# Ordering the Pool engine's padding fills of `e2` and `xr` before their readers in the hand-synchronised gather and cross-layer pipeline

A Trainium2 kernel in raw Bass, reviewed for correctness before it was run.

## The reference

~~~python
import numpy as np
import jax
import jax.numpy as jnp
def _softmax(x, axis=-1):
    return jax.nn.softmax(x, axis=axis)
def _gelu(x):
    return jax.nn.gelu(x, approximate=True)
def _silu(x):
    return jax.nn.silu(x)
def _sigmoid(x):
    return jax.nn.sigmoid(x)
def _layernorm(x, axis=-1, eps=1e-05):
    m = jnp.mean(x, axis=axis, keepdims=True)
    v = jnp.var(x, axis=axis, keepdims=True)
    return (x - m) / jnp.sqrt(v + eps)
def _scatter_add(tgt, idx, src, axis=0):
    return tgt.at[idx].add(src)
def _segment_sum(src, seg, n):
    return jax.ops.segment_sum(src, seg, n)
kernel_name = 'mk_dlrm_tower_d1_rec_r8_be330f'
def setup_inputs(seed: int=0):
    np.random.seed(seed)
    _w = jnp.asarray
    def _rec_inputs():
        import jax
        import jax.numpy as jnp
        _tk = jax.random.key(seed)
        dense_ctx = jax.random.normal(jax.random.fold_in(_tk, 190), (512, 16), jnp.float32)
        ids = jnp.stack([jax.random.randint(jax.random.fold_in(_tk, 200 + f), (512,), 0, v, jnp.int32) for f, v in enumerate([1250, 1250, 125000, 1250, 1000, 1000, 12500, 1250, 12500, 125000, 125000, 1250, 12500, 1250, 12500, 1000, 12500, 1250, 1250, 12500, 1250, 1250, 1000, 125000, 12500, 1250, 1250, 12500, 1000, 125000, 125000, 125000, 1000, 1250, 125000, 125000, 12500, 12500, 12500])], axis=1)
        tbl_0 = 0.05 * jax.random.normal(jax.random.fold_in(_tk, 500 + 0), (1250, 16), jnp.float32)
        tbl_1 = 0.05 * jax.random.normal(jax.random.fold_in(_tk, 500 + 1), (1250, 16), jnp.float32)
        tbl_2 = 0.05 * jax.random.normal(jax.random.fold_in(_tk, 500 + 2), (125000, 16), jnp.float32)
        tbl_3 = 0.05 * jax.random.normal(jax.random.fold_in(_tk, 500 + 3), (1250, 16), jnp.float32)
        tbl_4 = 0.05 * jax.random.normal(jax.random.fold_in(_tk, 500 + 4), (1000, 16), jnp.float32)
        tbl_5 = 0.05 * jax.random.normal(jax.random.fold_in(_tk, 500 + 5), (1000, 16), jnp.float32)
        tbl_6 = 0.05 * jax.random.normal(jax.random.fold_in(_tk, 500 + 6), (12500, 16), jnp.float32)
        tbl_7 = 0.05 * jax.random.normal(jax.random.fold_in(_tk, 500 + 7), (1250, 16), jnp.float32)
        tbl_8 = 0.05 * jax.random.normal(jax.random.fold_in(_tk, 500 + 8), (12500, 16), jnp.float32)
        tbl_9 = 0.05 * jax.random.normal(jax.random.fold_in(_tk, 500 + 9), (125000, 16), jnp.float32)
        tbl_10 = 0.05 * jax.random.normal(jax.random.fold_in(_tk, 500 + 10), (125000, 16), jnp.float32)
        tbl_11 = 0.05 * jax.random.normal(jax.random.fold_in(_tk, 500 + 11), (1250, 16), jnp.float32)
        tbl_12 = 0.05 * jax.random.normal(jax.random.fold_in(_tk, 500 + 12), (12500, 16), jnp.float32)
        tbl_13 = 0.05 * jax.random.normal(jax.random.fold_in(_tk, 500 + 13), (1250, 16), jnp.float32)
        tbl_14 = 0.05 * jax.random.normal(jax.random.fold_in(_tk, 500 + 14), (12500, 16), jnp.float32)
        tbl_15 = 0.05 * jax.random.normal(jax.random.fold_in(_tk, 500 + 15), (1000, 16), jnp.float32)
        tbl_16 = 0.05 * jax.random.normal(jax.random.fold_in(_tk, 500 + 16), (12500, 16), jnp.float32)
        tbl_17 = 0.05 * jax.random.normal(jax.random.fold_in(_tk, 500 + 17), (1250, 16), jnp.float32)
        tbl_18 = 0.05 * jax.random.normal(jax.random.fold_in(_tk, 500 + 18), (1250, 16), jnp.float32)
        tbl_19 = 0.05 * jax.random.normal(jax.random.fold_in(_tk, 500 + 19), (12500, 16), jnp.float32)
        tbl_20 = 0.05 * jax.random.normal(jax.random.fold_in(_tk, 500 + 20), (1250, 16), jnp.float32)
        tbl_21 = 0.05 * jax.random.normal(jax.random.fold_in(_tk, 500 + 21), (1250, 16), jnp.float32)
        tbl_22 = 0.05 * jax.random.normal(jax.random.fold_in(_tk, 500 + 22), (1000, 16), jnp.float32)
        tbl_23 = 0.05 * jax.random.normal(jax.random.fold_in(_tk, 500 + 23), (125000, 16), jnp.float32)
        tbl_24 = 0.05 * jax.random.normal(jax.random.fold_in(_tk, 500 + 24), (12500, 16), jnp.float32)
        tbl_25 = 0.05 * jax.random.normal(jax.random.fold_in(_tk, 500 + 25), (1250, 16), jnp.float32)
        tbl_26 = 0.05 * jax.random.normal(jax.random.fold_in(_tk, 500 + 26), (1250, 16), jnp.float32)
        tbl_27 = 0.05 * jax.random.normal(jax.random.fold_in(_tk, 500 + 27), (12500, 16), jnp.float32)
        tbl_28 = 0.05 * jax.random.normal(jax.random.fold_in(_tk, 500 + 28), (1000, 16), jnp.float32)
        tbl_29 = 0.05 * jax.random.normal(jax.random.fold_in(_tk, 500 + 29), (125000, 16), jnp.float32)
        tbl_30 = 0.05 * jax.random.normal(jax.random.fold_in(_tk, 500 + 30), (125000, 16), jnp.float32)
        tbl_31 = 0.05 * jax.random.normal(jax.random.fold_in(_tk, 500 + 31), (125000, 16), jnp.float32)
        tbl_32 = 0.05 * jax.random.normal(jax.random.fold_in(_tk, 500 + 32), (1000, 16), jnp.float32)
        tbl_33 = 0.05 * jax.random.normal(jax.random.fold_in(_tk, 500 + 33), (1250, 16), jnp.float32)
        tbl_34 = 0.05 * jax.random.normal(jax.random.fold_in(_tk, 500 + 34), (125000, 16), jnp.float32)
        tbl_35 = 0.05 * jax.random.normal(jax.random.fold_in(_tk, 500 + 35), (125000, 16), jnp.float32)
        tbl_36 = 0.05 * jax.random.normal(jax.random.fold_in(_tk, 500 + 36), (12500, 16), jnp.float32)
        tbl_37 = 0.05 * jax.random.normal(jax.random.fold_in(_tk, 500 + 37), (12500, 16), jnp.float32)
        tbl_38 = 0.05 * jax.random.normal(jax.random.fold_in(_tk, 500 + 38), (12500, 16), jnp.float32)
        _rk = jax.random.fold_in(_tk, 7)
        W_top1 = 0.05 * jax.random.normal(jax.random.fold_in(_tk, 801), (400, 512), jnp.float32)
        W_top2 = 0.0441942 * jax.random.normal(jax.random.fold_in(_tk, 802), (512, 256), jnp.float32)
        W_top3 = 0.0625 * jax.random.normal(jax.random.fold_in(_tk, 803), (256, 1), jnp.float32)
        b_top1 = jnp.zeros((512,), jnp.float32)
        b_top2 = jnp.zeros((256,), jnp.float32)
        return (dense_ctx, ids, tbl_0, tbl_1, tbl_2, tbl_3, tbl_4, tbl_5, tbl_6, tbl_7, tbl_8, tbl_9, tbl_10, tbl_11, tbl_12, tbl_13, tbl_14, tbl_15, tbl_16, tbl_17, tbl_18, tbl_19, tbl_20, tbl_21, tbl_22, tbl_23, tbl_24, tbl_25, tbl_26, tbl_27, tbl_28, tbl_29, tbl_30, tbl_31, tbl_32, tbl_33, tbl_34, tbl_35, tbl_36, tbl_37, tbl_38, W_top1, b_top1, W_top2, b_top2, W_top3)
    dense_ctx, ids, tbl_0, tbl_1, tbl_2, tbl_3, tbl_4, tbl_5, tbl_6, tbl_7, tbl_8, tbl_9, tbl_10, tbl_11, tbl_12, tbl_13, tbl_14, tbl_15, tbl_16, tbl_17, tbl_18, tbl_19, tbl_20, tbl_21, tbl_22, tbl_23, tbl_24, tbl_25, tbl_26, tbl_27, tbl_28, tbl_29, tbl_30, tbl_31, tbl_32, tbl_33, tbl_34, tbl_35, tbl_36, tbl_37, tbl_38, W_top1, b_top1, W_top2, b_top2, W_top3 = _rec_inputs()
    def _L0_rec_setup():
        import jax, jax.numpy as jnp
        import numpy as np
        B, F0, D = (256, 39, 16)
        CROSS = [128, 128, 128]
        key = jax.random.key(seed)
        k0, k1, k2, k3 = jax.random.split(key, 4)
        inputs = jax.random.normal(k0, (B, F0, D), dtype=jnp.float32)
        f0 = jax.random.normal(k1, (F0 * F0, CROSS[0]), dtype=jnp.float32) * 0.05
        f1 = jax.random.normal(k2, (CROSS[0] * F0, CROSS[1]), dtype=jnp.float32) * 0.05
        f2 = jax.random.normal(k3, (CROSS[1] * F0, CROSS[2]), dtype=jnp.float32) * 0.05
        return {'inputs': inputs, 'f0': f0, 'f1': f1, 'f2': f2}
    _L0_rec_all = _L0_rec_setup()
    _L0_rec_in = {k: v for k, v in _L0_rec_all.items() if k in ('f0', 'f1', 'f2')}
    del _L0_rec_all
    return {'dense_ctx': dense_ctx, 'ids': ids, 'tbl_0': tbl_0, 'tbl_1': tbl_1, 'tbl_2': tbl_2, 'tbl_3': tbl_3, 'tbl_4': tbl_4, 'tbl_5': tbl_5, 'tbl_6': tbl_6, 'tbl_7': tbl_7, 'tbl_8': tbl_8, 'tbl_9': tbl_9, 'tbl_10': tbl_10, 'tbl_11': tbl_11, 'tbl_12': tbl_12, 'tbl_13': tbl_13, 'tbl_14': tbl_14, 'tbl_15': tbl_15, 'tbl_16': tbl_16, 'tbl_17': tbl_17, 'tbl_18': tbl_18, 'tbl_19': tbl_19, 'tbl_20': tbl_20, 'tbl_21': tbl_21, 'tbl_22': tbl_22, 'tbl_23': tbl_23, 'tbl_24': tbl_24, 'tbl_25': tbl_25, 'tbl_26': tbl_26, 'tbl_27': tbl_27, 'tbl_28': tbl_28, 'tbl_29': tbl_29, 'tbl_30': tbl_30, 'tbl_31': tbl_31, 'tbl_32': tbl_32, 'tbl_33': tbl_33, 'tbl_34': tbl_34, 'tbl_35': tbl_35, 'tbl_36': tbl_36, 'tbl_37': tbl_37, 'tbl_38': tbl_38, 'W_top1': W_top1, 'b_top1': b_top1, 'W_top2': W_top2, 'b_top2': b_top2, 'W_top3': W_top3, 'L0_rec_f0': _L0_rec_in['f0'], 'L0_rec_f1': _L0_rec_in['f1'], 'L0_rec_f2': _L0_rec_in['f2']}
def reference(dense_ctx, ids, tbl_0, tbl_1, tbl_2, tbl_3, tbl_4, tbl_5, tbl_6, tbl_7, tbl_8, tbl_9, tbl_10, tbl_11, tbl_12, tbl_13, tbl_14, tbl_15, tbl_16, tbl_17, tbl_18, tbl_19, tbl_20, tbl_21, tbl_22, tbl_23, tbl_24, tbl_25, tbl_26, tbl_27, tbl_28, tbl_29, tbl_30, tbl_31, tbl_32, tbl_33, tbl_34, tbl_35, tbl_36, tbl_37, tbl_38, W_top1, b_top1, W_top2, b_top2, W_top3, L0_rec_f0, L0_rec_f1, L0_rec_f2):
    import jax
    import jax.numpy as jnp
    def _L0_rec_ref(inputs, f0, f1, f2):
        import jax, jax.numpy as jnp
        import numpy as np
        B, F0, D = (256, 39, 16)
        CROSS = [128, 128, 128]
        filters = [f0, f1, f2]
        x0 = inputs
        xk = inputs
        outs = []
        for W in filters:
            b, f, d = x0.shape
            g = xk.shape[1]
            z = jnp.einsum('bfd,bgd->bfgd', x0, xk).reshape(b, f * g, d)
            cur = jnp.einsum('bpd,pm->bmd', z, W)
            outs.append(cur)
            xk = cur
        result = jnp.concatenate(outs, axis=1)
        return jnp.sum(result, axis=-1)
    e = jnp.stack([tbl_0[ids[:, 0]], tbl_1[ids[:, 1]], tbl_2[ids[:, 2]], tbl_3[ids[:, 3]], tbl_4[ids[:, 4]], tbl_5[ids[:, 5]], tbl_6[ids[:, 6]], tbl_7[ids[:, 7]], tbl_8[ids[:, 8]], tbl_9[ids[:, 9]], tbl_10[ids[:, 10]], tbl_11[ids[:, 11]], tbl_12[ids[:, 12]], tbl_13[ids[:, 13]], tbl_14[ids[:, 14]], tbl_15[ids[:, 15]], tbl_16[ids[:, 16]], tbl_17[ids[:, 17]], tbl_18[ids[:, 18]], tbl_19[ids[:, 19]], tbl_20[ids[:, 20]], tbl_21[ids[:, 21]], tbl_22[ids[:, 22]], tbl_23[ids[:, 23]], tbl_24[ids[:, 24]], tbl_25[ids[:, 25]], tbl_26[ids[:, 26]], tbl_27[ids[:, 27]], tbl_28[ids[:, 28]], tbl_29[ids[:, 29]], tbl_30[ids[:, 30]], tbl_31[ids[:, 31]], tbl_32[ids[:, 32]], tbl_33[ids[:, 33]], tbl_34[ids[:, 34]], tbl_35[ids[:, 35]], tbl_36[ids[:, 36]], tbl_37[ids[:, 37]], tbl_38[ids[:, 38]]], axis=1)
    z = _L0_rec_ref(e, L0_rec_f0, L0_rec_f1, L0_rec_f2)
    z = z.reshape(z.shape[0], -1)
    h = jnp.concatenate([z, dense_ctx], axis=1)
    h = jnp.maximum(h @ W_top1 + b_top1, 0.0)
    h = jnp.maximum(h @ W_top2 + b_top2, 0.0)
    y = h @ W_top3
    return y
_drawn_inputs = setup_inputs
def setup_inputs(seed=0):
    import zlib
    import numpy as np
    out = dict(_drawn_inputs(seed))
    spreads = {'b_top1': (0.0, 0.599), 'b_top2': (0.0, 0.28)}
    factors = {'tbl_0': 4.515,
     'tbl_1': 5.243,
     'tbl_2': 4.574,
     'tbl_3': 4.603,
     'tbl_4': 4.798,
     'tbl_5': 5.076,
     'tbl_6': 4.436,
     'tbl_7': 4.767,
     'tbl_8': 5.235,
     'tbl_9': 4.362,
     'tbl_10': 5.098,
     'tbl_11': 4.538,
     'tbl_12': 4.389,
     'tbl_13': 4.455,
     'tbl_14': 4.898,
     'tbl_15': 4.639,
     'tbl_16': 5.266,
     'tbl_17': 5.144,
     'tbl_18': 5.23,
     'tbl_19': 5.447,
     'tbl_20': 5.055,
     'tbl_21': 4.843,
     'tbl_22': 4.649,
     'tbl_23': 4.821,
     'tbl_24': 4.794,
     'tbl_25': 4.652,
     'tbl_26': 4.886,
     'tbl_27': 5.057,
     'tbl_28': 4.917,
     'tbl_29': 4.853,
     'tbl_30': 5.17,
     'tbl_31': 4.585,
     'tbl_32': 4.836,
     'tbl_33': 4.614,
     'tbl_34': 4.977,
     'tbl_35': 4.569,
     'tbl_36': 4.833,
     'tbl_37': 5.114,
     'tbl_38': 5.095,
     'L0_rec_f1': 5.146,
     'L0_rec_f2': 8.0}
    for name, (base, spread) in spreads.items():
        noise = np.random.default_rng([zlib.crc32(name.encode()), seed]).standard_normal(out[name].shape)
        drawn = base * np.exp(spread * noise) if base else spread * noise
        out[name] = jnp.asarray(drawn.astype(out[name].dtype))
    for name, factor in factors.items():
        out[name] = (out[name] * factor).astype(out[name].dtype)
    return out
~~~

## The kernel before

This version failed with a data race:

~~~text
RaceCondition: Single-core race (core 0)
READ(e2) without proper synchronization with prior op WRITE(e2) which is Pool instruction #5, but this READ is only synchronized with Pool instructions through #4.
Prior Instruction I-86 :  PL Memset out=[dt.float32@e2_set+39:[[1648, 128], [103, 16], [1, 25]]] mode=Const constant=0 
Current Instruction I-2921 :  PE Matmult wait:S[e2_done]>=1 out=[dt.float32@b_ps_set:[[1024, 103], [1, 128]]] in=[dt.float32@ident_set:[[128, 128], [1, 128]], dt.float32@e2_set:[[1648, 128], [1, 103]]] start_tensor_calc=True stop_tensor_calc=True is_transpose=True tile_size=(128, 128) tile_position=(0, 0) 
~~~

~~~python
from contextlib import ExitStack
import concourse.bass as bass
from concourse import mybir
ALU = mybir.AluOpType
ACT = mybir.ActivationFunctionType
AX = mybir.AxisListType
F32 = mybir.dt.float32
F32R = mybir.dt.float32r
I32 = mybir.dt.int32
U32 = mybir.dt.uint32
P = 128
NF = 39
D = 16
B = 512
H = 128
B8 = P // D
GT = 4
NG = B // (B8 * GT)
TG = P // (B8 * GT)
NTURN = NG // TG
GROWS = GT * P
LO = 64
KX = LO + NF
KREP = 3
NPAIR = KREP * NF
NJ = 7
NK = (NF + 1) // 2
LASTP = (NK - KREP * (NJ - 1)) * NF
FQ = 4
NQ = (NF + FQ - 1) // FQ
ACT_Q = [0, 2, 4, 5, 7, 9]
DVE_Q = [1, 3, 6, 8]
NSLOT = sum(min(FQ, NF - FQ * q) for q in ACT_Q)
HALF = (NSLOT + 1) // 2
NT = 4
F1 = NF + 1
HID1, HID2 = 512, 256
ND = 16
C_ID, C_MASK, C_SEL = 0, P, P + B8
C_SELX = C_SEL + (NJ + 1) * NPAIR
NC_CONST = C_SELX + F1
def fields(q):
    return range(FQ * q, min(FQ * q + FQ, NF))
def build(nc, ids, tables, consts, w0a, w0b, w1, w2, dense_t, wt1, bt1, wt2, bt2, wt3, out):
    with ExitStack() as ctx:
        def sb(name, shape, dt=F32):
            return ctx.enter_context(nc.sbuf_tensor(name, shape, dt))
        def ps(name, shape):
            return ctx.enter_context(nc.psum_tensor(name, shape, F32))
        def sem(name):
            return ctx.enter_context(nc.semaphore(name))
        t_ps = ps("t_ps", [P, NT, 512])
        b_ps = ps("b_ps", [P, 2, 512])
        cur0_ps = ps("cur0_ps", [P, 512])
        misc_ps = ps("misc_ps", [P, 512])
        s_ps = misc_ps[:, 0:F1 * B8]
        xr_ps = misc_ps[:, F1 * B8:F1 * B8 + GT * F1]
        w1hi = sb("w1hi", [P, NF * H], F32R)
        w1lo = sb("w1lo", [P, NF * H], F32R)
        w2_sb = sb("w2_sb", [P, NF, H])
        s_sb = sb("s_sb", [P, F1, P])
        w1_stage = s_sb[:, 0:NF, :].rearrange("p f m -> p (f m)")
        prod = sb("prod", [P, 2, NSLOT, H])
        stage = prod[:, :, :, :].rearrange("p a s m -> p (a s m)")
        c_stage = stage[:, 0:NC_CONST]
        w0a_st = stage[:, NC_CONST:NC_CONST + NJ * H]
        w0b_st = stage[:, NC_CONST + NJ * H:NC_CONST + 2 * NJ * H]
        ident = sb("ident", [P, P])
        mask = sb("mask", [P, B8])
        sel = sb("sel", [P, NC_CONST - C_SEL], F32R)
        selx = sel[0:KX, C_SELX - C_SEL:C_SELX - C_SEL + F1]
        w0s = sb("w0s", [P, NJ * H])
        idx = sb("idx", [P, NF], I32)
        e_sb = sb("e_sb", [P, NF, D])
        e2 = sb("e2", [P, D, KX])
        xt = sb("xt", [P, TG * GROWS], F32R)
        xs = sb("xs", [P, GROWS], F32R)
        a3 = sb("a3", [P, GROWS])
        z = sb("z", [P, 2, GROWS])
        chi = sb("chi", [P, GROWS], F32R)
        clo = sb("clo", [P, GROWS], F32R)
        xr = sb("xr", [P, GT, F1])
        xbd = sb("xbd", [P, 2, F1, B8])
        cur1 = sb("cur1", [P, 2, H])
        z0t = sb("z0t", [P, B])
        z1t = sb("z1t", [P, B])
        z2t = sb("z2t", [P, B])
        dt_sb = sb("dt_sb", [ND, B])
        wt1_sb = sb("wt1_sb", [P, 3, HID1])
        wt1d_sb = sb("wt1d_sb", [ND, HID1])
        wt2_sb = sb("wt2_sb", [P, HID1 // P, HID2])
        wt3_sb = sb("wt3_sb", [P, HID2 // P])
        b1_sb = sb("b1_sb", [P, HID1 // P])
        b2_sb = sb("b2_sb", [P, HID2 // P])
        h1t = stage[:, 0:HID1 // P * B].rearrange("p (n b) -> p n b", b=B)
        h2t = stage[:, HID1 // P * B:(HID1 + HID2) // P * B].rearrange("p (n b) -> p n b", b=B)
        y_sb = sb("y_sb", [1, B])
        idx_in = sem("idx_in")
        const_in = sem("const_in")
        w0_in = sem("w0_in")
        w1_in = sem("w1_in")
        w2_in = sem("w2_in")
        top_in = sem("top_in")
        gathered = sem("gathered")
        consts_done = sem("consts_done")
        w0_added = sem("w0_added")
        w0_done = sem("w0_done")
        w1hi_done = sem("w1hi_done")
        w1lo_done = sem("w1lo_done")
        e2_hi = sem("e2_hi")
        e2_done = sem("e2_done")
        xt_mm = sem("xt_mm")
        xt_done = sem("xt_done")
        xs_done = sem("xs_done")
        a3_mm = sem("a3_mm")
        a3_done = sem("a3_done")
        xr_mm = sem("xr_mm")
        xr_done = sem("xr_done")
        b_mm = sem("b_mm")
        z_done = sem("z_done")
        z_used = sem("z_used")
        chi_done = sem("chi_done")
        clo_done = sem("clo_done")
        t_ready = sem("t_ready")
        act_done = sem("act_done")
        dve_done = sem("dve_done")
        halved = sem("halved")
        pool_step = sem("pool_step")
        cur1_done = sem("cur1_done")
        xbd_done = sem("xbd_done")
        s_mm = sem("s_mm")
        s_done = sem("s_done")
        out2_mm = sem("out2_mm")
        out2_done = sem("out2_done")
        h1_mm = sem("h1_mm")
        h1_done = sem("h1_done")
        h2_mm = sem("h2_mm")
        h2_done = sem("h2_done")
        y_mm = sem("y_mm")
        y_done = sem("y_done")
        y_out = sem("y_out")
        block = ctx.enter_context(nc.Block())
        def walk(eng, body):
            with eng.Fori(0, NG - TG, TG) as g0:
                with eng.Fori(0, TG - 1) as gi:
                    body(g0 + gi, gi, False, False)
                body(g0 + (TG - 1), TG - 1, True, False)
            with eng.Fori(0, TG - 1) as gi:
                body(gi + (NG - TG), gi, False, False)
            body(NG - 1, TG - 1, False, True)
        @block.sync
        def _(sp):
            sp.dma_start(idx[:, :], ids[0:P, :]).then_inc(idx_in, 16)
            sp.dma_start(c_stage, consts).then_inc(const_in, 16)
            sp.dma_start(w0a_st[0:NPAIR, :].rearrange("p (j m) -> p j m", m=H), w0a).then_inc(w0_in, 16)
            sp.dma_start(w0b_st[0:NPAIR, :].rearrange("p (j m) -> p j m", m=H), w0b).then_inc(w0_in, 16)
            sp.dma_start(w2_sb[:, :, :], w2.rearrange("(f h) m -> h f m", h=H)).then_inc(w2_in, 16)
            sp.dma_start(wt1_sb[:, :, :], wt1[0:3 * P, :].rearrange("(k p) n -> p k n", p=P)).then_inc(top_in, 16)
            sp.dma_start(wt1d_sb[:, :], wt1[3 * P:3 * P + ND, :]).then_inc(top_in, 16)
            sp.dma_start(wt2_sb[:, :, :], wt2.rearrange("(k p) n -> p k n", p=P)).then_inc(top_in, 16)
            sp.dma_start(wt3_sb[:, :], wt3).then_inc(top_in, 16)
            sp.dma_start(b1_sb[:, :], bt1).then_inc(top_in, 16)
            sp.dma_start(b2_sb[:, :], bt2).then_inc(top_in, 16)
            sp.dma_start(dt_sb[:, :], dense_t).then_inc(top_in, 16)
            with sp.Fori(1, NTURN) as turn:
                sp.wait_ge(gathered, turn * (16 * NF))
                sp.dma_start(idx[:, :], ids[bass.ts(turn, P), :]).then_inc(idx_in, 16)
            sp.wait_ge(y_done, 1)
            sp.dma_start(out, y_sb[:, :]).then_inc(y_out, 16)
            sp.wait_ge(y_out, 16)
        @block.gpsimd
        def _(pool):
            def gather(fs):
                for f in fs:
                    nc.gpsimd.indirect_dma_start(
                        out=e_sb[:, f, :], out_offset=None, in_=tables[f],
                        in_offset=bass.IndirectOffsetOnAxis(ap=idx[:, f:f + 1].bitcast(U32), axis=0),
                    ).then_inc(gathered, 16)
            def tile(t, s, xr_count):
                u = s % 2
                v = prod[:, u, :, :]
                pool.wait_ge(xr_done, xr_count)
                if not isinstance(t, int) or t >= 2:
                    pool.wait_ge(s_mm, t - 1)
                nc.gpsimd.tensor_tensor(
                    xbd[:, u, :, :],
                    xr[:, s, :].rearrange("p (f o) -> p f o", o=1).broadcast_to([P, F1, B8]),
                    mask[:, :].rearrange("p (o b) -> p o b", o=1).broadcast_to([P, F1, B8]),
                    ALU.mult).then_inc(xbd_done, 1)
                pool.wait_ge(halved, t + 1)
                nc.gpsimd.tensor_tensor(v[:, 0:6, :], v[:, 0:6, :], v[:, 6:12, :], ALU.add).then_inc(pool_step, 1)
                pool.wait_ge(pool_step, t * 3 + 1)
                nc.gpsimd.tensor_tensor(v[:, 0:3, :], v[:, 0:3, :], v[:, 3:6, :], ALU.add).then_inc(pool_step, 1)
                pool.wait_ge(pool_step, t * 3 + 2)
                nc.gpsimd.tensor_tensor(v[:, 0, :], v[:, 0, :], v[:, 1, :], ALU.add).then_inc(pool_step, 1)
                pool.wait_ge(pool_step, t * 3 + 3)
                nc.gpsimd.tensor_tensor(cur1[:, u, :], v[:, 0, :], v[:, 2, :], ALU.add).then_inc(cur1_done, 1)
            def body(g, last, fs):
                for n in range(1, GT if last else GT + 1):
                    tile(g * GT + n, n % GT, g * 2 + (1, 1, 2, 3)[n - 1])
                    gather(fs[(n - 1) * len(fs) // GT:n * len(fs) // GT])
            nc.gpsimd.memset(e2[:, :, NF:LO], 0.0)
            nc.gpsimd.memset(xr[:, :, NF:F1], 1.0)
            pool.wait_ge(idx_in, 16)
            gather(range(NF))
            pool.wait_ge(consts_done, 3)
            tile(0, 0, 1)
            with pool.Fori(0, NG - TG, TG) as g0:
                pool.wait_ge(e2_done, pool.snap(g0 // TG) + 1)
                pool.wait_ge(idx_in, pool.snap(g0 // TG) * 16 + 32)
                for gi in range(TG):
                    body(g0 + gi, False, range(NF * gi // 3, NF * (gi + 1) // 3) if gi < 3 else [])
            with pool.Fori(NG - TG, NG - 1) as g:
                body(g, False, [])
            body(NG - 1, True, [])
        @block.scalar
        def _(act):
            def multiply(t, s, k):
                q = ACT_Q[k]
                act.wait_ge(t_ready, t * NQ + (q + 1))
                bank = (s * NQ + q) % NT
                for i, f in enumerate(fields(q)):
                    ins = nc.scalar.activation(prod[:, s % 2, FQ * k + i, :], t_ps[:, bank, i * H:(i + 1) * H],
                                               ACT.Copy, scale=xr[:, s, f:f + 1])
                ins.then_inc(act_done, 1)
            def xt_out(turn):
                for n in range(D // 4):
                    act.wait_ge(xt_mm, turn * 4 + (n + 1))
                    nc.scalar.activation(
                        xt[0:KX, :].rearrange("p (t d b) -> p d t b", d=D, b=B8)[:, 4 * n:4 * n + 4],
                        b_ps[0:KX, n % 2, :].rearrange("p (d t b) -> p d t b", d=4, b=B8),
                        ACT.Copy).then_inc(xt_done, 1)
            def xs_copy(g, gi, turn):
                if not isinstance(g, int) or g > 0:
                    act.wait_ge(b_mm, g * NJ)
                act.wait_ge(xt_done, turn * 4 + 4)
                src = xt[0:KX, bass.ts(gi, GROWS)]
                nc.scalar.activation(xs[0:KX, :], src, ACT.Copy).then_inc(xs_done, 1)
            def a3_out(g):
                act.wait_ge(a3_mm, g + 1)
                nc.scalar.activation(a3[0:NPAIR, :], b_ps[0:NPAIR, 0, :], ACT.Copy).then_inc(a3_done, 1)
            def xr_out(g, lo, hi):
                act.wait_ge(xr_mm, g + 1)
                if not isinstance(g, int) or g > 0:
                    act.wait_ge(dve_done, g * (GT * len(DVE_Q)) - (GT - hi) * len(DVE_Q))
                    act.wait_ge(xbd_done, g * GT - (GT - hi))
                nc.scalar.activation(xr[:, lo:hi, 0:NF],
                                     xr_ps.rearrange("p (t f) -> p t f", f=F1)[:, lo:hi, 0:NF],
                                     ACT.Copy).then_inc(xr_done, 1)
            def chi_out(g, lo, hi):
                act.wait_ge(z_used, g * NJ + NJ)
                if not isinstance(g, int) or g > 0:
                    act.wait_ge(t_ready, g * (GT * NQ) - (GT - hi) * NQ)
                nc.scalar.activation(chi[:, lo * P:hi * P], cur0_ps[:, lo * P:hi * P],
                                     ACT.Copy).then_inc(chi_done, 1)
            def s_out(t, col):
                act.wait_ge(s_mm, t + 1)
                nc.scalar.activation(s_sb[:, :, bass.ds(col, B8)],
                                     s_ps.rearrange("p (f b) -> p f b", b=B8), ACT.Copy).then_inc(s_done, 1)
            def out2_out(turn):
                act.wait_ge(out2_mm, turn + 1)
                nc.scalar.activation(z2t[:, bass.ts(turn, P)], cur0_ps[:, 0:P], ACT.Copy)
                nc.scalar.activation(z1t[:, bass.ts(turn, P)], s_sb[:, NF, :], ACT.Copy).then_inc(out2_done, 1)
            def body(g, gi, turn, last):
                for n in range(1, GT if last else GT + 1):
                    t, s = g * GT + n, n % GT
                    act.wait_ge(cur1_done, t - 1)
                    for k in range(len(ACT_Q)):
                        multiply(t, s, k)
                        if last:
                            pass
                        elif n == 1 and k == 2 and turn:
                            xt_out(act.snap(g // TG) + 1)
                        elif n == 1 and k == 3:
                            if turn:
                                xs_copy(g + 1, 0, act.snap(g // TG) + 1)
                            else:
                                xs_copy(g + 1, gi + 1, act.snap(g // TG))
                        elif n == 2 and k == 0:
                            a3_out(g + 1)
                        elif n == 3 and k == 3:
                            xr_out(g + 1, 0, GT - 1)
                            chi_out(g + 1, 0, GT - 1)
                        elif n == 4 and k == 1:
                            chi_out(g + 1, GT - 1, GT)
                        elif n == 4 and k == 3:
                            xr_out(g + 1, GT - 1, GT)
                    s_out(t - 1, gi * (GT * B8) + (n - 1) * B8)
                if turn:
                    out2_out(act.snap(g // TG))
            act.dma_start(w1_stage.rearrange("p (f m) -> p f m", m=H),
                          w1.rearrange("(f h) m -> h f m", h=H)).then_inc(w1_in, 16)
            act.wait_ge(w1_in, 16)
            nc.scalar.activation(w1hi[:, :], w1_stage, ACT.Copy).then_inc(w1hi_done, 1)
            xt_out(0)
            xs_copy(0, 0, 0)
            a3_out(0)
            xr_out(0, 0, GT - 1)
            xr_out(0, GT - 1, GT)
            chi_out(0, 0, GT - 1)
            chi_out(0, GT - 1, GT)
            act.wait_ge(consts_done, 3)
            act.wait_ge(w0_done, 1)
            for k in range(len(ACT_Q)):
                multiply(0, 0, k)
            walk(act, body)
            s_out(NG * GT - 1, (TG * GT - 1) * B8)
            out2_out(NTURN - 1)
            for n in range(HID1 // P):
                act.wait_ge(h1_mm, n + 1)
                nc.scalar.activation(h1t[:, n, :], t_ps[:, n, :], ACT.Relu, bias=b1_sb[:, n:n + 1]).then_inc(h1_done, 1)
            for n in range(HID2 // P):
                act.wait_ge(h2_mm, n + 1)
                nc.scalar.activation(h2t[:, n, :], b_ps[:, n, :], ACT.Relu, bias=b2_sb[:, n:n + 1]).then_inc(h2_done, 1)
            act.wait_ge(y_mm, 1)
            nc.scalar.activation(y_sb[:, :], misc_ps[0:1, :], ACT.Copy).then_inc(y_done, 1)
        @block.vector
        def _(dve):
            def split_e(turn):
                dve.wait_ge(gathered, turn * (16 * NF) + 16 * NF)
                if not isinstance(turn, int) or turn > 0:
                    dve.wait_ge(xt_mm, turn * 4)
                src = e_sb[:, :, :].rearrange("p f d -> p d f")
                nc.vector.tensor_copy(e2[:, :, 0:NF].bitcast(F32R), src).then_inc(e2_hi, 1)
                dve.wait_ge(e2_hi, turn + 1)
                nc.vector.tensor_tensor(e2[:, :, LO:KX], src, e2[:, :, 0:NF], ALU.subtract).then_inc(e2_done, 1)
            def pair_product(g, j):
                dve.wait_ge(b_mm, g * NJ + (j + 1))
                if j == 0:
                    dve.wait_ge(a3_done, g + 1)
                if not isinstance(g, int) or g > 0 or j >= 2:
                    dve.wait_ge(z_used, g * NJ + max(j - 1, 0))
                n = NPAIR if j < NJ - 1 else LASTP
                nc.vector.tensor_tensor(z[0:n, j % 2, :], b_ps[0:n, (j + 1) % 2, :], a3[0:n, :],
                                        ALU.mult).then_inc(z_done, 1)
            def clo_out(g, lo, hi):
                dve.wait_ge(chi_done, g * 2 + (1 if hi < GT else 2))
                c = slice(lo * P, hi * P)
                nc.vector.tensor_tensor(clo[:, c], cur0_ps[:, c], chi[:, c].bitcast(F32),
                                        ALU.subtract).then_inc(clo_done, 1)
            def sum_cur0(g):
                dve.wait_ge(z_used, g * NJ + NJ)
                nc.vector.tensor_reduce(z0t[:, bass.ts(g, GT * B8)].rearrange("p (t b) -> p t b", b=B8),
                                        cur0_ps[:, :].rearrange("p (t d b) -> p t b d", d=D, b=B8),
                                        AX.X, ALU.add)
            def fused(t, s, k):
                q = DVE_Q[k]
                dve.wait_ge(t_ready, t * NQ + (q + 1))
                dve.wait_ge(act_done, t * len(ACT_Q) + (k + 1))
                bank = (s * NQ + q) % NT
                for i, f in enumerate(fields(q)):
                    v = prod[:, s % 2, FQ * k + i, :]
                    ins = nc.vector.scalar_tensor_tensor(out=v, in0=t_ps[:, bank, i * H:(i + 1) * H],
                                                         scalar=xr[:, s, f:f + 1], in1=v,
                                                         op0=ALU.mult, op1=ALU.add)
                ins.then_inc(dve_done, 1)
            def halve(t, s):
                dve.wait_ge(act_done, t * len(ACT_Q) + len(ACT_Q))
                dve.wait_ge(dve_done, t * len(DVE_Q) + len(DVE_Q))
                v = prod[:, s % 2, :, :]
                n = NSLOT - HALF
                nc.vector.tensor_tensor(v[:, 0:n, :], v[:, 0:n, :], v[:, HALF:NSLOT, :], ALU.add).then_inc(halved, 1)
            def body(g, gi, turn, last):
                for n in range(1, GT if last else GT + 1):
                    t, s = g * GT + n, n % GT
                    if n == 1 and turn:
                        split_e(dve.snap(g // TG) + 1)
                    for k in range(len(DVE_Q)):
                        fused(t, s, k)
                        if last:
                            pass
                        elif n == 2:
                            pair_product(g + 1, k)
                        elif n == 3 and k < 3:
                            pair_product(g + 1, 4 + k)
                        elif n == 4 and k == 1:
                            clo_out(g + 1, GT - 1, GT)
                    halve(t, s)
                    if n == 3 and not last:
                        clo_out(g + 1, 0, GT - 1)
                        sum_cur0(g + 1)
            dve.wait_ge(const_in, 16)
            nc.vector.tensor_copy(ident[:, :], c_stage[:, C_ID:C_ID + P]).then_inc(consts_done, 1)
            nc.vector.tensor_copy(mask[:, :], c_stage[:, C_MASK:C_MASK + B8]).then_inc(consts_done, 1)
            nc.vector.tensor_copy(sel[:, :], c_stage[:, C_SEL:NC_CONST]).then_inc(consts_done, 1)
            dve.wait_ge(w0_in, 32)
            nc.vector.tensor_tensor(w0s[0:NPAIR, :], w0a_st[0:NPAIR, :], w0b_st[0:NPAIR, :], ALU.add).then_inc(w0_added, 1)
            dve.wait_ge(w0_added, 1)
            nc.vector.tensor_copy(w0s[0:NF, 0:H], w0a_st[0:NF, 0:H]).then_inc(w0_done, 1)
            dve.wait_ge(w1hi_done, 1)
            nc.vector.tensor_tensor(w1lo[:, :], w1_stage, w1hi[:, :].bitcast(F32), ALU.subtract).then_inc(w1lo_done, 1)
            split_e(0)
            for j in range(NJ):
                pair_product(0, j)
            clo_out(0, 0, GT - 1)
            sum_cur0(0)
            clo_out(0, GT - 1, GT)
            for k in range(len(DVE_Q)):
                fused(0, 0, k)
            halve(0, 0)
            walk(dve, body)
        @block.tensor
        def _(pe):
            def transposes(turn, n):
                if n == 0:
                    pe.wait_ge(e2_done, turn + 1)
                    if not isinstance(turn, int) or turn > 0:
                        pe.wait_ge(z_done, turn * (TG * NJ))
                if n >= 2:
                    pe.wait_ge(xt_done, turn * 4 + (n - 1))
                for i in range(4):
                    ins = nc.tensor.transpose(b_ps[0:KX, n % 2, i * P:(i + 1) * P], e2[:, 4 * n + i, :], ident[:, :])
                ins.then_inc(xt_mm, 1)
            def spread_a(g):
                pe.wait_ge(xs_done, g + 1)
                if not isinstance(g, int) or g > 0:
                    pe.wait_ge(z_done, g * NJ)
                nc.tensor.matmul(b_ps[0:NPAIR, 0, :], sel[0:KX, 0:NPAIR], xs[0:KX, :],
                                 start=True, stop=True).then_inc(a3_mm, 1)
            def row_major(g):
                if not isinstance(g, int) or g > 0:
                    pe.wait_ge(xr_done, g * 2)
                for i in range(GT):
                    ins = nc.tensor.matmul(xr_ps[:, i * F1:(i + 1) * F1], xs[0:KX, i * P:(i + 1) * P], selx,
                                           start=True, stop=True, skip_group_check=True)
                ins.then_inc(xr_mm, 1)
            def spread_b(g, j):
                if j == 1:
                    pe.wait_ge(a3_done, g + 1)
                if j >= 2:
                    pe.wait_ge(z_done, g * NJ + (j - 1))
                c = (1 + j) * NPAIR
                nc.tensor.matmul(b_ps[0:NPAIR, (j + 1) % 2, :], sel[0:KX, c:c + NPAIR], xs[0:KX, :],
                                 start=True, stop=True).then_inc(b_mm, 1)
            def contract0(g, j):
                if j == 0 and (not isinstance(g, int) or g > 0):
                    pe.wait_ge(clo_done, g * 2)
                pe.wait_ge(z_done, g * NJ + (j + 1))
                n = NPAIR if j < NJ - 1 else LASTP
                nc.tensor.matmul(cur0_ps[:, :], w0s[0:n, j * H:(j + 1) * H], z[0:n, j % 2, :],
                                 start=(j == 0), stop=(j == NJ - 1)).then_inc(z_used, 1)
            def free_bank(t, q):
                q, t = (q - NT, t) if q >= NT else (q - NT + NQ, t - 1)
                if isinstance(t, int) and t < 0:
                    return
                if q in ACT_Q:
                    pe.wait_ge(act_done, t * len(ACT_Q) + (ACT_Q.index(q) + 1))
                else:
                    pe.wait_ge(dve_done, t * len(DVE_Q) + (DVE_Q.index(q) + 1))
            def contract1(t, s, q):
                free_bank(t, q)
                c = slice(s * P, (s + 1) * P)
                w = slice(FQ * q * H, (fields(q)[-1] + 1) * H)
                o = t_ps[:, (s * NQ + q) % NT, 0:w.stop - w.start]
                nc.tensor.matmul(o, chi[:, c], w1hi[:, w], start=True, stop=False)
                nc.tensor.matmul(o, chi[:, c], w1lo[:, w], start=False, stop=False)
                nc.tensor.matmul(o, clo[:, c], w1hi[:, w], start=False, stop=True).then_inc(t_ready, 1)
            def contract_d(t, s):
                u = s % 2
                pe.wait_ge(cur1_done, t + 1)
                pe.wait_ge(xbd_done, t + 1)
                pe.wait_ge(s_done, t)
                nc.tensor.matmul(s_ps, cur1[:, u, :], xbd[:, u, :, :].rearrange("p f b -> p (f b)"),
                                 start=True, stop=True, skip_group_check=True).then_inc(s_mm, 1)
            def layer2(g):
                pe.wait_ge(s_done, g * GT + GT)
                for f in range(NF):
                    ins = nc.tensor.matmul(cur0_ps[:, 0:P], w2_sb[:, f, :], s_sb[:, f, :],
                                           start=(f == 0), stop=(f == NF - 1))
                ins.then_inc(out2_mm, 1)
            def body(g, gi, turn, last):
                for n in range(1, GT if last else GT + 1):
                    t, s = g * GT + n, n % GT
                    if n == 3:
                        pe.wait_ge(clo_done, g * 2 + 2)
                    if n == 4:
                        pe.wait_ge(clo_done, g * 2 + 3)
                    for q in range(NQ):
                        contract1(t, s, q)
                        if q == 8:
                            contract_d(t - 1, (n - 1) % GT)
                        if last:
                            continue
                        if n == 1:
                            if turn and q in (2, 3, 4, 5):
                                transposes(pe.snap(g // TG) + 1, q - 2)
                            if q == 9:
                                spread_a(g + 1)
                                row_major(g + 1)
                                spread_b(g + 1, 0)
                        if n == 2:
                            if q == 0:
                                spread_b(g + 1, 1)
                            if q in (2, 4, 6, 8):
                                contract0(g + 1, q // 2 - 1)
                                spread_b(g + 1, q // 2 + 1)
                        if n == 3:
                            if q == 0:
                                contract0(g + 1, 4)
                                spread_b(g + 1, 6)
                            if q == 2:
                                contract0(g + 1, 5)
                            if q == 4:
                                contract0(g + 1, 6)
                if turn:
                    pe.wait_ge(clo_done, g * 2 + 4)
                    layer2(g)
            pe.wait_ge(consts_done, 3)
            for n in range(D // 4):
                transposes(0, n)
            spread_a(0)
            row_major(0)
            spread_b(0, 0)
            spread_b(0, 1)
            pe.wait_ge(w0_done, 1)
            for j in range(NJ):
                contract0(0, j)
                if j + 2 < NJ:
                    spread_b(0, j + 2)
            pe.wait_ge(clo_done, 1)
            pe.wait_ge(w1lo_done, 1)
            for q in range(NQ):
                contract1(0, 0, q)
            pe.wait_ge(w2_in, 16)
            walk(pe, body)
            contract_d(NG * GT - 1, GT - 1)
            layer2(NG - 1)
            pe.wait_ge(top_in, 7 * 16)
            pe.wait_ge(out2_done, NTURN)
            for n in range(HID1 // P):
                c = slice(n * P, (n + 1) * P)
                for k, x in enumerate((z0t, z1t, z2t)):
                    nc.tensor.matmul(t_ps[:, n, :], wt1_sb[:, k, c], x[:, :], start=(k == 0), stop=False)
                nc.tensor.matmul(t_ps[:, n, :], wt1d_sb[:, c], dt_sb[:, :], start=False, stop=True).then_inc(h1_mm, 1)
            for n in range(HID2 // P):
                for k in range(HID1 // P):
                    if n == 0:
                        pe.wait_ge(h1_done, k + 1)
                    ins = nc.tensor.matmul(b_ps[:, n, :], wt2_sb[:, k, n * P:(n + 1) * P], h1t[:, k, :],
                                           start=(k == 0), stop=(k == HID1 // P - 1))
                ins.then_inc(h2_mm, 1)
            for k in range(HID2 // P):
                pe.wait_ge(h2_done, k + 1)
                ins = nc.tensor.matmul(misc_ps[0:1, :], wt3_sb[:, k:k + 1], h2t[:, k, :],
                                       start=(k == 0), stop=(k == HID2 // P - 1))
            ins.then_inc(y_mm, 1)
def _constants():
    import numpy as np
    c = np.zeros((P, NC_CONST), np.float32)
    c[:, C_ID:C_ID + P] = np.eye(P)
    for row in range(P):
        c[row, C_MASK + row % B8] = 1.0
    for p in range(NPAIR):
        f = p % NF
        for r in (f, LO + f):
            c[r, C_SEL + p] = 1.0
        for j in range(NJ):
            g = (f + KREP * j + p // NF) % NF
            for r in (g, LO + g):
                c[r, C_SEL + (1 + j) * NPAIR + p] = 1.0
    for f in range(NF):
        for r in (f, LO + f):
            c[r, C_SELX + f] = 1.0
    return c
def kernel(**inputs):
    import numpy as np
    import concourse.bacc as bacc
    from concourse.bass_utils import run_bass_kernel_spmd
    f0 = np.asarray(inputs["L0_rec_f0"])
    w0a = np.zeros((NPAIR, NJ, H), f0.dtype)
    w0b = np.zeros((NPAIR, NJ, H), f0.dtype)
    for j in range(NJ):
        for kk in range(KREP):
            k = KREP * j + kk
            if k < NK:
                f = np.arange(NF)
                g = (f + k) % NF
                w0a[kk * NF:(kk + 1) * NF, j] = f0[f * NF + g]
                w0b[kk * NF:(kk + 1) * NF, j] = f0[g * NF + f]
    nc = bacc.Bacc("TRN2", target_bir_lowering=False, num_devices=1)
    arrays = {}
    def dram(name, a):
        a = np.ascontiguousarray(a)
        arrays[name] = a
        return nc.dram_tensor(name, a.shape, mybir.dt.from_np(a.dtype), kind="ExternalInput").ap()
    def by_partition(a):
        return np.asarray(a).reshape(-1, P).T
    args = [
        dram("ids", inputs["ids"]),
        [dram(f"tbl_{f}", inputs[f"tbl_{f}"]) for f in range(NF)],
        dram("consts", _constants()),
        dram("w0a", w0a), dram("w0b", w0b),
        dram("w1", inputs["L0_rec_f1"]), dram("w2", inputs["L0_rec_f2"]),
        dram("dense_t", np.asarray(inputs["dense_ctx"]).T),
        dram("w_top1", inputs["W_top1"]), dram("b_top1", by_partition(inputs["b_top1"])),
        dram("w_top2", inputs["W_top2"]), dram("b_top2", by_partition(inputs["b_top2"])),
        dram("w_top3", by_partition(inputs["W_top3"])),
        nc.dram_tensor("y", (1, B), F32, kind="ExternalOutput").ap(),
    ]
    build(nc, *args)
    return run_bass_kernel_spmd(nc, [arrays], core_ids=[0]).results[0]["y"].reshape(B, 1)
~~~

## The change

The kernel gathers 39 embedding rows per sample, runs three cross layers and a small top network, with raw semaphores pipelining five engines over 16 groups of four tiles. This version gives the two constant fills on Pool a completion semaphore, `padded`. TensorE waits for both fills before it transposes `e2`, and Pool waits for them before its first tile reads the ones column of `xr`. The reported unordered read of `e2` should thereby be closed, with nothing else in the schedule changed.

~~~diff
--- before.py
+++ after.py
@@ -101,8 +101,9 @@
         w1_in = sem("w1_in")
         w2_in = sem("w2_in")
         top_in = sem("top_in")
         gathered = sem("gathered")
+        padded = sem("padded")
         consts_done = sem("consts_done")
         w0_added = sem("w0_added")
         w0_done = sem("w0_done")
         w1hi_done = sem("w1hi_done")
@@ -198,13 +199,14 @@
             def body(g, last, fs):
                 for n in range(1, GT if last else GT + 1):
                     tile(g * GT + n, n % GT, g * 2 + (1, 1, 2, 3)[n - 1])
                     gather(fs[(n - 1) * len(fs) // GT:n * len(fs) // GT])
-            nc.gpsimd.memset(e2[:, :, NF:LO], 0.0)
-            nc.gpsimd.memset(xr[:, :, NF:F1], 1.0)
+            nc.gpsimd.memset(e2[:, :, NF:LO], 0.0).then_inc(padded, 1)
+            nc.gpsimd.memset(xr[:, :, NF:F1], 1.0).then_inc(padded, 1)
             pool.wait_ge(idx_in, 16)
             gather(range(NF))
             pool.wait_ge(consts_done, 3)
+            pool.wait_ge(padded, 2)
             tile(0, 0, 1)
             with pool.Fori(0, NG - TG, TG) as g0:
                 pool.wait_ge(e2_done, pool.snap(g0 // TG) + 1)
                 pool.wait_ge(idx_in, pool.snap(g0 // TG) * 16 + 32)
@@ -505,8 +507,9 @@
                 if turn:
                     pe.wait_ge(clo_done, g * 2 + 4)
                     layer2(g)
             pe.wait_ge(consts_done, 3)
+            pe.wait_ge(padded, 2)
             for n in range(D // 4):
                 transposes(0, n)
             spread_a(0)
             row_major(0)
~~~

## The check

The check is the build for the chip, then a run in the instruction-level simulator with its race detector on. The run must end, and the outputs must be finite and agree with the reference within bounds. The ways it can end:

A. it passes
B. a data race: two accesses to the same memory (SBUF, PSUM or DRAM) that nothing orders, a PSUM bank conflict among them
C. a semaphore race: a wait that different increments can meet, or an increment or clear that is not ordered with a wait and can change what the wait sees
D. deadlock or hang: instructions wait on each other for ever, whether the build finds the cycle, the simulator stops, or the run times out
E. NaN or inf turns up in an output or on the way
F. wrong values: finite, but they differ from the reference by more than the check allows
G. a read of memory that was never written or still holds another tile's data, or an access out of bounds
H. the build refuses the kernel: no space, an operand or instruction that the hardware rules do not allow, or a check of the builder such as low-precision accumulation
I. the chip stops the program with an error

## The review, before the run

**The change itself.** Two Pool memsets each add 1 to `padded`. TensorE and Pool each wait for 2, which only both fills together can reach. The fills occur once and the sums never fall, so later turns are covered. Pool's wait also orders its own read of `xr[:, s, 39]`. VectorE and ScalarE write other columns of `e2` and `xr`. The reported race is closed.

The old run stopped at the first transpose, so everything after it is untested.

**Prologue: safe.**
- `b_ps`: transposes 2 and 3 wait on `xt_done`; `spread_a(0)` waits on `xs_done`, which follows all four `xt_out` copies; each `spread_b` with j >= 2 waits for the product that read its bank.
- `z`: `pair_product` waits on `z_used` two steps back.
- `prod` as staging: ScalarE waits for `consts_done` 3 and `w0_done` before it overwrites it.
- `w1_stage` inside `s_sb`: TensorE waits on `w1lo_done` before any `s_mm`.
- `xr` read by ScalarE after its own write: ordered through `chi_done`, `clo_done` and `t_ready`.

**Steady state, buffers: safe.**
- `t_ps`: `free_bank` names the user four steps back, and 40 steps per group keep the bank number right.
- `prod`: `cur1_done >= t - 1`. `xbd` and `cur1`: `s_mm >= t - 1`.
- `chi` and `clo`: `t_ready >= 40g` or `40g - 10`.
- `gathered`: Pool starts the next 39 gathers only after `e2_done` and the next `idx_in`, so 624 per turn is unambiguous.
- `cur0_ps`: `clo_done` also covers `sum_cur0`, which precedes the last `clo_out` of its group.
- SBUF is about 165 KiB per partition; PSUM is exactly 8 banks.

**Steady state, progress.** The first-layer work for group g+1 is woven into the tiles of group g. VectorE runs `fused(t, s, k)` first and then a product, with `DVE_Q = [1, 3, 6, 8]`. TensorE runs `contract1(t, s, q)` and then a contraction.

For n == 2 it works. Contractions 0 to 3 sit at q = 2, 4, 6, 8; their products follow the fused steps for q = 1, 3, 6, 8, which are already issued.

For n == 3 it does not. Take g = 0, t = 3:
- The prologue gives `z_done` = 7, and tile n == 2 adds four, so it is 11.
- TensorE issues `contract1(3, 3, 0)`, so `t_ready` becomes 31. At `if q == 0` it then enters `contract0(g + 1, 4)`, which waits for `z_done >= 1*7 + 5 = 12`.
- The twelfth increment is `pair_product(g + 1, 4 + k)` with k = 0. VectorE reaches it only after `fused(3, 3, 0)`, where q = 1, which waits for `t_ready >= 3*10 + 2 = 32`.
- The 32nd increment is `contract1(3, 3, 1)`, which TensorE issues after the blocked contraction.

Each waits for the other. ScalarE can consume q = 0 and then needs `t_ready >= 33`; Pool needs `halved >= 4`. No other code raises `z_done` or `t_ready`. The next placements have the same inversion: contraction 5 at q == 2 needs the product after q = 3, and contraction 6 at q == 4 needs the one after q = 6.

**What could fire earlier.** `s_ps` and `xr_ps` share one bank. In the first body, `row_major(1)` after q == 9 is not ordered against ScalarE's `s_out(0)`, at disjoint columns. In the prologue `chi_out(0, 3, 4)` and `clo_out(0, 0, 3)` both read `cur0_ps`, unordered. The Trainium skill's PSUM page says such same-bank accesses collide on the chip even at different addresses. If the detector works by bank, one of these precedes the stall. By element it reports nothing.

**Numerics.** The hi/lo splits and the three-term product look sound, but the run should not reach an output.

Least trust: the `if n == 3` contraction placements in TensorE's `body`, against VectorE's `elif n == 3 and k < 3`.

Chances: A 2, B 14, C 2, D 77, E 1, F 1, G 1, H 1, I 1.

Forecast: D.

## The result

The version failed with a data race.

~~~text
PsumBankConflict: PSUM bank conflict (core 0): DVE READ(cur0_ps) and the earlier Activation READ(cur0_ps) both use PSUM bank 6, partitions 0-31, and nothing orders them: the earlier instruction is Activation instruction #12 and engine DVE is only synchronized with Activation instructions through #11. Two engines may not access one 2048-byte PSUM bank within the same 32-partition quadrant at the same time, reads included and whether or not their bytes overlap (here partitions 0-127 on Activation and 0-127 on DVE): the bank is one single-ported RAM per partition and the hardware does not arbitrate. On trn2 the NEFF runs to completion and NRT reports TRAINIUM_NC_ERROR_TYPE_PSUM_COLLISION (NRT_EXEC_COMPLETED_WITH_ERR, code 1004), a colliding read can return corrupted data and a colliding Activation or DVE write is mostly dropped; measured for every pairing of a PE write, an Activation read or write and a DVE read or write in one block, clean across quadrants and across banks. Order the two with a semaphore wait, or put them on different banks. (neuron-cc's scheduler fences such pairs, in a pass concourse does not run; Tile serializes the accesses to each PSUM bank.)
Prior Instruction I-902 : ACT Activation wait:S[z_used]>=7 out=[dt.float32r@chi_set+384:[[512, 128], [1, 128]]] in=[dt.float32@cur0_ps_set+384:[[512, 128], [1, 128]], 0, 1, 0] func=ActivationFunctionType.Copy  update:S[chi_done]++1
Current Instruction I-1915 : DVE TensorTensor wait:S[chi_done]>=1 out=[dt.float32r@clo_set:[[512, 128], [1, 384]]] in=[dt.float32@cur0_ps_set:[[512, 128], [1, 384]], dt.float32@chi_set:[[512, 128], [1, 384]]] op=AluOpType.subtract  update:S[clo_done]++1
~~~

## The repair

A later version passed the same check. Against the failing version:

~~~diff
--- before.py
+++ after.py
@@ -122,6 +122,7 @@
         z_used = sem("z_used")
         chi_done = sem("chi_done")
         clo_done = sem("clo_done")
+        summed0 = sem("summed0")
         t_ready = sem("t_ready")
         act_done = sem("act_done")
         dve_done = sem("dve_done")
@@ -225,8 +226,8 @@
                     ins = nc.scalar.activation(prod[:, s % 2, FQ * k + i, :], t_ps[:, bank, i * H:(i + 1) * H],
                                                ACT.Copy, scale=xr[:, s, f:f + 1])
                 ins.then_inc(act_done, 1)
-            def xt_out(turn):
-                for n in range(D // 4):
+            def xt_out(turn, ns):
+                for n in ns:
                     act.wait_ge(xt_mm, turn * 4 + (n + 1))
                     nc.scalar.activation(
                         xt[0:KX, :].rearrange("p (t d b) -> p d t b", d=D, b=B8)[:, 4 * n:4 * n + 4],
@@ -251,6 +252,8 @@
                                      ACT.Copy).then_inc(xr_done, 1)
             def chi_out(g, lo, hi):
                 act.wait_ge(z_used, g * NJ + NJ)
+                if hi == GT:
+                    act.wait_ge(summed0, g + 1)
                 if not isinstance(g, int) or g > 0:
                     act.wait_ge(t_ready, g * (GT * NQ) - (GT - hi) * NQ)
                 nc.scalar.activation(chi[:, lo * P:hi * P], cur0_ps[:, lo * P:hi * P],
@@ -271,17 +274,17 @@
                         multiply(t, s, k)
                         if last:
                             pass
-                        elif n == 1 and k == 2 and turn:
-                            xt_out(act.snap(g // TG) + 1)
-                        elif n == 1 and k == 3:
-                            if turn:
+                        elif n == 1 and k in (2, 3) and turn:
+                            xt_out(act.snap(g // TG) + 1, (2 * k - 4, 2 * k - 3))
+                            if k == 3:
                                 xs_copy(g + 1, 0, act.snap(g // TG) + 1)
-                            else:
-                                xs_copy(g + 1, gi + 1, act.snap(g // TG))
-                        elif n == 2 and k == 0:
+                        elif n == 1 and k == 2:
+                            xs_copy(g + 1, gi + 1, act.snap(g // TG))
+                        elif n == 1 and k == 4:
                             a3_out(g + 1)
                         elif n == 3 and k == 3:
                             xr_out(g + 1, 0, GT - 1)
+                        elif n == 3 and k == 4:
                             chi_out(g + 1, 0, GT - 1)
                         elif n == 4 and k == 1:
                             chi_out(g + 1, GT - 1, GT)
@@ -294,7 +297,7 @@
                           w1.rearrange("(f h) m -> h f m", h=H)).then_inc(w1_in, 16)
             act.wait_ge(w1_in, 16)
             nc.scalar.activation(w1hi[:, :], w1_stage, ACT.Copy).then_inc(w1hi_done, 1)
-            xt_out(0)
+            xt_out(0, range(D // 4))
             xs_copy(0, 0, 0)
             a3_out(0)
             xr_out(0, 0, GT - 1)
@@ -344,7 +347,7 @@
                 dve.wait_ge(z_used, g * NJ + NJ)
                 nc.vector.tensor_reduce(z0t[:, bass.ts(g, GT * B8)].rearrange("p (t b) -> p t b", b=B8),
                                         cur0_ps[:, :].rearrange("p (t d b) -> p t b d", d=D, b=B8),
-                                        AX.X, ALU.add)
+                                        AX.X, ALU.add).then_inc(summed0, 1)
             def fused(t, s, k):
                 q = DVE_Q[k]
                 dve.wait_ge(t_ready, t * NQ + (q + 1))
@@ -371,15 +374,18 @@
                         fused(t, s, k)
                         if last:
                             pass
+                        elif n == 1 and k == 3:
+                            pair_product(g + 1, 0)
                         elif n == 2:
-                            pair_product(g + 1, k)
-                        elif n == 3 and k < 3:
-                            pair_product(g + 1, 4 + k)
+                            pair_product(g + 1, 1 + k)
+                        elif n == 3 and k < 2:
+                            pair_product(g + 1, 5 + k)
+                        elif n == 3 and k == 3:
+                            clo_out(g + 1, 0, GT - 1)
                         elif n == 4 and k == 1:
                             clo_out(g + 1, GT - 1, GT)
                     halve(t, s)
                     if n == 3 and not last:
-                        clo_out(g + 1, 0, GT - 1)
                         sum_cur0(g + 1)
             dve.wait_ge(const_in, 16)
             nc.vector.tensor_copy(ident[:, :], c_stage[:, C_ID:C_ID + P]).then_inc(consts_done, 1)
@@ -422,6 +428,7 @@
             def row_major(g):
                 if not isinstance(g, int) or g > 0:
                     pe.wait_ge(xr_done, g * 2)
+                    pe.wait_ge(s_done, g * GT - (GT - 1))
                 for i in range(GT):
                     ins = nc.tensor.matmul(xr_ps[:, i * F1:(i + 1) * F1], xs[0:KX, i * P:(i + 1) * P], selx,
                                            start=True, stop=True, skip_group_check=True)
@@ -480,30 +487,26 @@
                     for q in range(NQ):
                         contract1(t, s, q)
                         if q == 8:
+                            if n >= 3 and not last:
+                                pe.wait_ge(xr_done, g * 2 + n)
                             contract_d(t - 1, (n - 1) % GT)
                         if last:
                             continue
                         if n == 1:
                             if turn and q in (2, 3, 4, 5):
                                 transposes(pe.snap(g // TG) + 1, q - 2)
-                            if q == 9:
+                            if q == 6:
                                 spread_a(g + 1)
-                                row_major(g + 1)
-                                spread_b(g + 1, 0)
-                        if n == 2:
-                            if q == 0:
-                                spread_b(g + 1, 1)
-                            if q in (2, 4, 6, 8):
-                                contract0(g + 1, q // 2 - 1)
-                                spread_b(g + 1, q // 2 + 1)
-                        if n == 3:
-                            if q == 0:
-                                contract0(g + 1, 4)
-                                spread_b(g + 1, 6)
-                            if q == 2:
-                                contract0(g + 1, 5)
-                            if q == 4:
-                                contract0(g + 1, 6)
+                            if q in (8, 9):
+                                spread_b(g + 1, q - 8)
+                        if (n, q) == (2, 4):
+                            row_major(g + 1)
+                        at = [(2, 0), (2, 3), (2, 5), (2, 8), (3, 0), (3, 3), (3, 5)]
+                        if (n, q) in at:
+                            j = at.index((n, q))
+                            contract0(g + 1, j)
+                            if j + 2 < NJ:
+                                spread_b(g + 1, j + 2)
                 if turn:
                     pe.wait_ge(clo_done, g * 2 + 4)
                     layer2(g)
~~~

## Which parts matter

Each of these was run through the same check:

- only the part of the repair at lines 382 to 425 (from `clo_out(g + 1, 0, GT - 1)`) of the failing version: failed with a data race, as before
- only the part of the repair at lines 483 to 506 (from `contract_d(t - 1, (n - 1) % GT)`) of the failing version: failed with a data race, as before
- the repair without its part at lines 347 to 377 (from `AX.X, ALU.add)`) of the failing version: deadlocked ("DeadlockException: Deadlock detected! / simulate(): machine quiescent with 46 timeline(s) still parked — deadlock: /   core 0 I-1923: parked on SemWait { wait: SyncWait { sync_type: semaphore, id: 125, ant_name: Some("chi_done"), wait_mode: sem_ge_imm, wait_value: Some(2), wait_reg: None }, receive_overhead_ns: 7 }")
- the repair without its part at lines 382 to 425 (from `clo_out(g + 1, 0, GT - 1)`) of the failing version: failed with a data race ("RaceCondition: Single-core race (core 0) / WRITE(clo) without proper synchronization with prior op READ(clo) which is PE instruction #186, but this WRITE is only synchronized with PE instructions through #177. / Prior Instruction I-3336 :  PE Matmult out=[dt.float32@t_ps_set+1024:[[2048, 128], [1, 512]]] in=[dt.float32r@w1hi_set+1024:[[4992, 128], [1, 512]], dt.float32r@clo_set:[[512, 128], [1, 128]]] start_tensor_calc=False stop_tensor_calc=True tile_size=(128, 128) tile_position=(0, 0)  update:S[t_ready]++1")
- the repair without its part at lines 483 to 506 (from `contract_d(t - 1, (n - 1) % GT)`) of the failing version: failed with a data race ("PsumBankConflict: PSUM bank conflict (core 0): Activation READ(misc_ps) and the earlier PE WRITE(misc_ps) both use PSUM bank 7, partitions 0-31, and nothing orders them: the earlier instruction is PE instruction #174 and engine Activation is only synchronized with PE instructions through #164. Two engines may not access one 2048-byte PSUM bank within the same 32-partition quadrant at the same time, reads included and whether or not their bytes overlap (here partitions 0-127 on PE and 0-127 on Activation): the bank is one single-ported RAM per partition a")

## Why

**The fault.** `cur0_ps = ps("cur0_ps", [P, 512])` is 512 float32 per partition, which is exactly one PSUM bank. In the prologue ScalarE drains it in two column pieces:

- `chi_out(0, 0, GT - 1)`
- `chi_out(0, GT - 1, GT)`

Both wait only for `z_used >= 7`, so the second runs straight behind the first. Each adds 1 to `chi_done`.

VectorE's `clo_out(0, 0, GT - 1)` waits for `chi_done >= 1`. That wait covers the first ScalarE read and nothing after it. VectorE then reads columns 0 to 383 of the bank while ScalarE may be reading columns 384 to 511.

The numbers agree. ScalarE's code order is the w1 DMA, the `w1hi` copy, four `xt` copies, `xs`, `a3`, two `xr` copies and two `chi` copies. The second `chi` copy is the twelfth. The message says VectorE is synchronised through #11 and names #12, which writes `chi_set+384`. The immediates `z_used>=7` and `chi_done>=1` are the g = 0 values, so this is the prologue.

`sum_cur0(0)` is in the same position. It reads the whole bank on VectorE after waiting for `z_used >= 7`, and nothing orders it against the second ScalarE copy. The loop repeats the pattern: `chi_out(g + 1, GT - 1, GT)` at n == 4 is not ordered after `sum_cur0(g + 1)`, which follows `halve` at n == 3.

**What removes it.** Three pieces do: the semaphore `summed0`, the `.then_inc(summed0, 1)` on the reduction in `sum_cur0`, and `act.wait_ge(summed0, g + 1)` when `hi == GT`. VectorE issues the first `clo_out` before `sum_cur0`. The bank is therefore read by ScalarE, then twice by VectorE, then by ScalarE, then by VectorE. This orders the engines and is a real cure.

**What the part runs show.**

- The two parts tried alone (lines 382 to 425 and 483 to 506) fail as before. They do not touch this fault.
- Without lines 347 to 377 the increment is missing. On VectorE the order is `clo_out(0, 0, GT - 1)`, `sum_cur0(0)`, `clo_out(0, GT - 1, GT)`, and the last is parked on `chi_done >= 2`. On ScalarE the second `chi_out(0, ...)` comes after the first and sits at its `summed0` wait, which nothing can meet.
- Without lines 382 to 425 the run passes the prologue. The old `clo_out` after `halve` then remains beside the new one at k == 3, so `clo` is written a second time while TensorE reads it. That failure comes from the split.
- Without lines 483 to 506 the run also passes the prologue and meets a separate conflict on `misc_ps`. Counting TensorE instructions, #174 is `contract_d(2, 2)` at n == 3, q == 8, and #164 is the last matmul of q == 5. The reader is thus `xr_out(g + 1, 0, GT - 1)` of the first group. The added wait `pe.wait_ge(xr_done, g * 2 + n)` is for this pair, and the `s_done` wait in `row_major` is for a sibling pair in the same bank.

The moves of `pair_product` and `contract0`, the split of `xt_out` and the shifts of `xs_copy` and `a3_out` do not bear on the reported message. The `padded` change is unrelated, and the old `e2` race did not return.

**Not settled.** The `summed0` pieces alone were not run. By the code, the `misc_ps` pairs and a stall at tile 3 (TensorE in `contract0(1, 4)`, VectorE in `fused(3, 3, 0)`) would remain in the failing version. No run reached that stall. Which of the scheduling moves are needed was not tested one by one.

## On a chip

Yes, it would do harm. The Trainium skill's PSUM page reports that ScalarE and VectorE reads overlapping in one bank and quadrant raise `PSUM_COLLISION` even at disjoint columns; the run ends with status 1004 and the colliding reads mostly return wrong data, which here can corrupt `chi`, `clo` or, through `sum_cur0`, `z0t`. By the code the second ScalarE copy may start as soon as the first ends, which is also when VectorE is released, so an overlap is likely.

## The review in hindsight

The review named the exact pair: "In the prologue `chi_out(0, 3, 4)` and `clo_out(0, 0, 3)` both read `cur0_ps`, unordered." It still chose D.

The step that went wrong is "If the detector works by bank, one of these precedes the stall. By element it reports nothing." The finding was left hanging on the detector and given 14. Yet the review itself cited the PSUM page's rule that same-bank accesses collide at different addresses, and `cur0_ps` at `[P, 512]` float32 is one bank. The list of endings also counts a PSUM bank conflict as B, and the prologue runs before tile 3, so a conflict there had to come first.

Its buffer list added to this. The line "`cur0_ps`: `clo_done` also covers `sum_cur0`" settles TensorE's next write only. In that list ScalarE's reads were not set against VectorE's, and `sum_cur0(0)` against the second copy was missed.

The n == 3 stall argument holds on the code and the repair moves VectorE's products one step earlier, but no run reached it. The doubt about `misc_ps` was well placed: a leave-out run failed on another pair in that bank.

## What to carry to other kernels

Treat a PSUM bank as one resource across TensorE, ScalarE and VectorE, reads included. When a tile is drained in pieces by one engine and read by another, check that every other piece in that bank is ordered before or after the reader, as well as the piece consumed. When several faults are found, put them in execution order first: an unordered pair in the prologue is reported before a stall in the loop. A fix that clears the first reported race exposes code no run has reached, so go through every bank shared by two engines again.
